# Reordering the software-pipelined pass schedule of the two graph layers, and a new layout for the stacked query and key tensors

A Trainium2 kernel in raw Bass, reviewed for correctness before it was run.

## The reference

~~~python
import numpy as np
import jax
import jax.numpy as jnp
def _softmax(x, axis=-1):
    return jax.nn.softmax(x, axis=axis)
def _gelu(x):
    return jax.nn.gelu(x, approximate=True)
def _silu(x):
    return jax.nn.silu(x)
def _sigmoid(x):
    return jax.nn.sigmoid(x)
def _layernorm(x, axis=-1, eps=1e-05):
    m = jnp.mean(x, axis=axis, keepdims=True)
    v = jnp.var(x, axis=axis, keepdims=True)
    return (x - m) / jnp.sqrt(v + eps)
def _scatter_add(tgt, idx, src, axis=0):
    return tgt.at[idx].add(src)
def _segment_sum(src, seg, n):
    return jax.ops.segment_sum(src, seg, n)
kernel_name = 'mk_adj_resnorm_d2_adj_r2_930bb2'
def setup_inputs(seed: int=0):
    np.random.seed(seed)
    _w = jnp.asarray
    def _rec_inputs():
        import jax
        import jax.numpy as jnp
        _gk = jax.random.key(seed)
        x = -0.0002422 + 1 * jax.random.normal(jax.random.fold_in(_gk, 1), (128, 128, 512), jnp.float32)
        _w = (1.0 + jnp.arange(128, dtype=jnp.float32)) ** (-0.5)
        _w = _w / _w.mean()
        _pij = jnp.clip(0.125 * _w[:, None] * _w[None, :], 0.0, 1.0)
        _a = jax.random.uniform(jax.random.fold_in(_gk, 2), (128, 128, 128)) < _pij
        adj = _a.astype(jnp.int32)
        return (x, adj)
    x, adj = _rec_inputs()
    def _L0_gnn_setup():
        import jax, jax.numpy as jnp
        import numpy as np
        IN_DIM = 512
        OUT_DIM = 512
        BATCH = 128
        NUM_OBJS = 100
        key = jax.random.key(seed)
        k1, k2, k3, k4, k5 = jax.random.split(key, 5)
        stdv = 1.0 / np.sqrt(OUT_DIM)
        feature = jax.random.normal(k1, (BATCH, NUM_OBJS, IN_DIM), dtype=jnp.float32)
        graph = jax.random.randint(k2, (BATCH, NUM_OBJS, NUM_OBJS), 0, 2, dtype=jnp.int32)
        weight = jax.random.uniform(k3, (IN_DIM, OUT_DIM), dtype=jnp.float32, minval=-stdv, maxval=stdv)
        wq = jax.random.uniform(k4, (IN_DIM, OUT_DIM), dtype=jnp.float32, minval=-stdv, maxval=stdv)
        wk = jax.random.uniform(k5, (IN_DIM, OUT_DIM), dtype=jnp.float32, minval=-stdv, maxval=stdv)
        return {'feature': feature, 'graph': graph, 'weight': weight, 'wq': wq, 'wk': wk}
    _L0_gnn_all = _L0_gnn_setup()
    _L0_gnn_in = {k: v for k, v in _L0_gnn_all.items() if k in ('weight', 'wq', 'wk')}
    del _L0_gnn_all
    def _L1_gnn_setup():
        import jax, jax.numpy as jnp
        import numpy as np
        import math
        D_MODEL = 512
        N_HEADS = 16
        D_HEAD = D_MODEL // N_HEADS
        B, S = (4, 1024)
        key = jax.random.key(seed)
        ks = jax.random.split(key, 10)
        x = jax.random.normal(ks[0], (B, S, D_MODEL), dtype=jnp.float32)
        mask = jax.random.randint(ks[1], (B, S, S), 0, 2, dtype=jnp.int32)
        eye = jnp.eye(S, dtype=jnp.int32)[None]
        mask = jnp.maximum(mask, eye)
        std = 1.0 / math.sqrt(D_MODEL)
        Wq = jax.random.normal(ks[2], (D_MODEL, D_MODEL), dtype=jnp.float32) * std
        Wk = jax.random.normal(ks[3], (D_MODEL, D_MODEL), dtype=jnp.float32) * std
        Wv = jax.random.normal(ks[4], (D_MODEL, D_MODEL), dtype=jnp.float32) * std
        Wo = jax.random.normal(ks[5], (D_MODEL, D_MODEL), dtype=jnp.float32) * std
        bq = jnp.zeros((D_MODEL,), dtype=jnp.float32)
        bk = jnp.zeros((D_MODEL,), dtype=jnp.float32)
        bv = jnp.zeros((D_MODEL,), dtype=jnp.float32)
        bo = jnp.zeros((D_MODEL,), dtype=jnp.float32)
        return {'x': x, 'mask': mask, 'Wq': Wq, 'bq': bq, 'Wk': Wk, 'bk': bk, 'Wv': Wv, 'bv': bv, 'Wo': Wo, 'bo': bo}
    _L1_gnn_all = _L1_gnn_setup()
    _L1_gnn_in = {k: v for k, v in _L1_gnn_all.items() if k in ('Wq', 'bq', 'Wk', 'bk', 'Wv', 'bv', 'Wo', 'bo')}
    del _L1_gnn_all
    return {'x': x, 'adj': adj, 'L0_gnn_weight': _L0_gnn_in['weight'], 'L0_gnn_wq': _L0_gnn_in['wq'], 'L0_gnn_wk': _L0_gnn_in['wk'], 'L1_gnn_Wq': _L1_gnn_in['Wq'], 'L1_gnn_bq': _L1_gnn_in['bq'], 'L1_gnn_Wk': _L1_gnn_in['Wk'], 'L1_gnn_bk': _L1_gnn_in['bk'], 'L1_gnn_Wv': _L1_gnn_in['Wv'], 'L1_gnn_bv': _L1_gnn_in['bv'], 'L1_gnn_Wo': _L1_gnn_in['Wo'], 'L1_gnn_bo': _L1_gnn_in['bo']}
def reference(x, adj, L0_gnn_weight, L0_gnn_wq, L0_gnn_wk, L1_gnn_Wq, L1_gnn_bq, L1_gnn_Wk, L1_gnn_bk, L1_gnn_Wv, L1_gnn_bv, L1_gnn_Wo, L1_gnn_bo):
    import jax
    import jax.numpy as jnp
    def _L0_gnn_ref(feature, graph, weight, wq, wk):
        import jax, jax.numpy as jnp
        import numpy as np
        IN_DIM = 512
        OUT_DIM = 512
        BATCH = 128
        NUM_OBJS = 100
        output = jnp.einsum('bni,io->bno', feature, weight)
        q = jnp.einsum('bni,io->bno', feature, wq)
        k = jnp.einsum('bni,io->bno', feature, wk)
        alpha = jnp.einsum('bno,bmo->bnm', q, k)
        alpha = jnp.maximum(alpha, 0.0) * (graph != 0).astype(alpha.dtype)
        alpha = jax.nn.softmax(alpha, axis=1)
        return jnp.einsum('bnm,bmo->bno', alpha, output)
    def _L1_gnn_ref(x, mask, Wq, bq, Wk, bk, Wv, bv, Wo, bo):
        import jax, jax.numpy as jnp
        import numpy as np
        import math
        D_MODEL = 512
        N_HEADS = 16
        D_HEAD = D_MODEL // N_HEADS
        B, S = (4, 1024)
        b, s, _ = x.shape
        scale = 1.0 / math.sqrt(D_HEAD)
        def heads(t):
            return t.reshape(b, s, N_HEADS, D_HEAD).transpose(0, 2, 1, 3)
        q = heads(x @ Wq + bq)
        k = heads(x @ Wk + bk)
        v = heads(x @ Wv + bv)
        scores = jnp.einsum('bhqd,bhkd->bhqk', q, k) * scale
        scores = jnp.where(mask[:, None] == 0, -jnp.inf, scores)
        attn = jax.nn.softmax(scores, axis=-1)
        out = jnp.einsum('bhqk,bhkd->bhqd', attn, v)
        out = out.transpose(0, 2, 1, 3).reshape(b, s, D_MODEL)
        return out @ Wo + bo
    x = _layernorm(x + _L0_gnn_ref(x, adj, L0_gnn_weight, L0_gnn_wq, L0_gnn_wk), axis=-1)
    x = _layernorm(x + _L1_gnn_ref(x, adj, L1_gnn_Wq, L1_gnn_bq, L1_gnn_Wk, L1_gnn_bk, L1_gnn_Wv, L1_gnn_bv, L1_gnn_Wo, L1_gnn_bo), axis=-1)
    return x
_drawn_inputs = setup_inputs
def setup_inputs(seed=0):
    import zlib
    import numpy as np
    out = dict(_drawn_inputs(seed))
    spreads = {'L1_gnn_bq': (0.0, 0.271),
     'L1_gnn_bk': (0.0, 0.8),
     'L1_gnn_bv': (0.0, 0.1),
     'L1_gnn_bo': (0.0, 0.1)}
    factors = {}
    for name, (base, spread) in spreads.items():
        noise = np.random.default_rng([zlib.crc32(name.encode()), seed]).standard_normal(out[name].shape)
        drawn = base * np.exp(spread * noise) if base else spread * noise
        out[name] = jnp.asarray(drawn.astype(out[name].dtype))
    for name, factor in factors.items():
        out[name] = (out[name] * factor).astype(out[name].dtype)
    return out
~~~

## The kernel before

This version passed the check below.

~~~python
from contextlib import ExitStack
import concourse.bass as bass
from concourse import mybir
F32 = mybir.dt.float32
F16 = mybir.dt.float16
I32 = mybir.dt.int32
ALU = mybir.AluOpType
ACT = mybir.ActivationFunctionType
AX_X = mybir.AxisListType.X
P = 128
EPS = 1e-5
HEADS = 16
DH = 32
GB = 4
KT = 4
D = KT * P
TOK = GB * P
QUADS = HEADS // 4
STEPS = GB * QUADS
X_SCALE = 8.0
W_SCALE = 32.0
PROJ = X_SCALE * W_SCALE
ALPHA_UNSCALE = 1.0 / (PROJ * X_SCALE)
P0_SCALE = 1024.0
P1_SCALE = 256.0
SCORE_UNSCALE = float(DH) ** -0.5 / (PROJ * PROJ)
MASKED = 1.0e30
SM_BUFS = 4
LATE = (2, 3)
LAST = GB - 1
def tick(s):
    out = []
    if s < STEPS:
        out.append(("S", s))
    if 0 <= s - 2 < STEPS:
        out.append(("pT", s - 2))
    if s < STEPS:
        out.append(("exp", s))
    if 0 <= s - 3 < STEPS:
        out.append(("PV", s - 3))
        if (s - 3) % QUADS == QUADS - 1:
            out.append(("o", (s - 3) // QUADS))
    return out
def pass_order():
    return [
        ("xT", 0), ("xT", 1), ("xT", 2), *tick(STEPS + 1), ("v", 2), ("adj01", 0), ("xT", 3), *tick(STEPS + 2),
        ("adjT", 0), ("adjT", 1), *tick(0),
        ("t", 0), ("oT", 3), ("x_parts", 0), *tick(1), ("t", 1), ("x_parts", 1), ("t", 2), ("x_parts", 2), *tick(2),
        ("t", 3), ("x_parts", 3), *tick(3),
        ("alpha", 0), ("alpha", 1), ("p0", 0), ("p0", 1), ("fin", 3), *tick(4), ("v", 3), ("mask_size", 0),
        ("z", 0), ("z", 1), ("z", 2), ("z", 3), ("norm1", 3), ("residual1", 3), *tick(5),
        ("g", 0), ("g", 1), ("norm0", 0), *tick(6), ("yT", 0), ("g", 2), ("norm0", 1), ("oT", 0), ("yT", 1), ("g", 3),
        ("norm0", 2), ("load_next", 0), *tick(7), ("yT", 2), ("fin", 0), ("norm0", 3), ("yT", 3), *tick(8),
        ("q", 0), ("norm1", 0), ("k", 0), *tick(9), ("q", 1), ("k", 1), *tick(10), ("q", 2), ("oT", 1), ("k", 2), *tick(11),
        ("fin", 1), ("q", 3), *tick(12), ("norm1", 1), ("k", 3), *tick(13),
        ("v", 0), *tick(14), ("v", 1), ("oT", 2), *tick(15), ("stack", 0), ("mask", 0), ("fin", 2), *tick(STEPS), ("norm1", 2),
        ("residual1", 0), ("residual1", 1), ("residual1", 2),
    ]
FRONT_STEPS = "x_parts xT adj01 adjT t alpha p0 mask_size z g norm0 yT q k stack mask load_next".split()
def age(what, k):
    if what == "v":
        return int(k in LATE)
    if what == "residual1":
        return int(k == LAST)
    if what in FRONT_STEPS:
        return 0
    late = k == LAST if what in ("o", "oT", "fin", "norm1") else (what, k) in tick(STEPS + 1) + tick(STEPS + 2)
    return 1 + int(late)
def order(lo, hi):
    return [step for step in pass_order() if lo <= age(*step) <= hi]
JOBS = [step for step in pass_order() if step[0] in ("xT", "adjT", "t", "alpha", "v", "z", "g", "yT", "q", "k")]
HI_JOBS = [step for step in JOBS if step[0] not in ("adjT", "alpha", "g")]
def count(group, per_group, k):
    reg, offset = group
    const = offset * per_group + k
    return const if reg is None else reg * per_group + const
def before(group, n):
    return (group[0], group[1] - n)
def is_at(group, n):
    return group[0] is None and group[1] == n
def graph_layers(nc, x, adj, w0, wq0, wk0, wq, bq, wk, bk, wv, bv, wo, bo, out):
    groups = x.shape[0] // GB
    x_d = x.rearrange("(g b) n d -> g b n d", b=GB)
    adj_d = adj.rearrange("(g b) n m -> g n b m", b=GB)
    out_d = out.rearrange("(g b) n d -> g b n d", b=GB)
    with ExitStack() as ctx:
        def sb(name, shape, dt=F32):
            return ctx.enter_context(nc.sbuf_tensor(name, shape, dt))
        def ps(name):
            return ctx.enter_context(nc.psum_tensor(name, [P, 512], F32))
        def sem(name):
            return ctx.enter_context(nc.semaphore(name))
        HI, LO = 0, 1
        W_A, W_0, W_Q, W_K, W_V, W_O = (sb(n, [P, 2, KT, D], F16) for n in ("W_A", "W_0", "W_Q", "W_K", "W_V", "W_O"))
        ident = sb("ident", [P, P])
        bqk = sb("bqk", [P, 2, KT])
        bvc = sb("bvc", [P, KT])
        bo_all = sb("bo_all", [P, D])
        mhalf = sb("mhalf", [P, 1])
        x_sb = sb("x_sb", [P, GB, D])
        adj_i = sb("adj_i", [P, GB, P], I32)
        adj01 = sb("adj01", [P, GB, P])
        adjT = sb("adjT", [P, GB, P])
        x_p = sb("x_p", [P, 2, GB, D], F16)
        xT = sb("xT", [P, 2, KT, TOK], F16)
        yT = sb("yT", [P, 2, KT, TOK], F16)
        bT = sb("bT", [P, 2, KT, TOK], F16)
        e0 = sb("e0", [P, GB, P])
        p0 = sb("p0", [P, 2, GB, P], F16)
        NMAX, NMAXU, SUM, INV, INVP = range(5)
        st0 = sb("st0", [P, 5, GB])
        y_sb = sb("y_sb", [P, GB, D])
        ln0 = sb("ln0", [P, GB, 10])
        qk = sb("qk", [P, 2, 2, KT, TOK], F16)
        keys = sb("keys", [P, 3, GB])
        maskb = sb("maskb", [P, GB, P])
        q_st = sb("q_st", [3 * DH, HEADS, TOK], F16)
        k_st = sb("k_st", [3 * DH, HEADS, TOK], F16)
        v_p = sb("v_p", [P, 2, GB, D], F16)
        yb = sb("yb", [P, GB, D])
        sm = sb("sm", [P, SM_BUFS, 4, P])
        nmax = sb("nmax", [P, SM_BUFS, 4])
        e1 = sb("e1", [P, 2, 4, P])
        esum = sb("esum", [P, 2, HEADS])
        einv = sb("einv", [P, HEADS])
        pT = sb("pT", [P, 2, 2, 4 * P], F16)
        o_sb = sb("o_sb", [P, D])
        oT = sb("oT", [P, 2, KT * P], F16)
        z_sb = sb("z_sb", [P, 2, D])
        ln1 = sb("ln1", [P, 2, 10])
        fbank = [ps(f"front{i}") for i in range(3)]
        s_bank, pt_bank, pv_bank, ot_bank, fin_bank = (ps(n) for n in ("s_bank", "pt_bank", "pv_bank", "ot_bank", "fin_bank"))
        w_loaded = [sem(f"w_loaded{n}") for n in range(6)]
        bias_loaded = sem("bias_loaded")
        ident_zero = sem("ident_zero")
        consts_ready = sem("consts_ready")
        turned = sem("turned")
        turned_q = sem("turned_q")
        turned_k = sem("turned_k")
        a_full = sem("a_full")
        w_hi = sem("w_hi")
        bv_ready = sem("bv_ready")
        bias_ready = sem("bias_ready")
        setup_done = sem("setup_done")
        x_loaded = sem("x_loaded")
        adj_loaded = sem("adj_loaded")
        f_full = sem("f_full")
        f_hi = sem("f_hi")
        f_free = sem("f_free")
        adj01_ready = sem("adj01_ready")
        xhi_ready = sem("xhi_ready")
        xlo_ready = sem("xlo_ready")
        a_max = sem("a_max")
        a_maxu = sem("a_maxu")
        a_exp = sem("a_exp")
        a_inv = sem("a_inv")
        a_invp = sem("a_invp")
        p0hi_ready = sem("p0hi_ready")
        p0_ready = sem("p0_ready")
        bn0 = sem("bn0")
        var0 = sem("var0")
        eps0 = sem("eps0")
        sum0 = sem("sum0")
        rstd0 = sem("rstd0")
        y_ready = sem("y_ready")
        keys_any = sem("keys_any")
        keys_inv = sem("keys_inv")
        keys_big = sem("keys_big")
        mask_ready = sem("mask_ready")
        stack_loaded = sem("stack_loaded")
        yb_ready = sem("yb_ready")
        s_full = sem("s_full")
        sm_ready = sem("sm_ready")
        nmax_ready = sem("nmax_ready")
        exp_done = sem("exp_done")
        pt_full = sem("pt_full")
        pthi_ready = sem("pthi_ready")
        pt_ready = sem("pt_ready")
        pv_done = sem("pv_done")
        einv_ready = sem("einv_ready")
        o_ready = sem("o_ready")
        ot_full = sem("ot_full")
        othi_ready = sem("othi_ready")
        ot_ready = sem("ot_ready")
        fin_full = sem("fin_full")
        z_ready = sem("z_ready")
        bn1 = sem("bn1")
        var1 = sem("var1")
        eps1 = sem("eps1")
        sum1 = sem("sum1")
        rstd1 = sem("rstd1")
        out_ready = sem("out_ready")
        out_stored = [sem(f"out_stored{n}") for n in range(2)]
        def wait(eng, s, value):
            if not (isinstance(value, int) and value <= 0):
                eng.wait_ge(s, value)
        def run_passes(eng, step):
            for p in (0, 1):
                for what, k in order(0, p):
                    step(what, k, (None, p - age(what, k)))
            with eng.Fori(2, groups) as i:
                for what, k in order(0, 2):
                    step(what, k, (i, -age(what, k)))
            for p in (0, 1):
                for what, k in order(1 + p, 2):
                    step(what, k, (None, groups + p - age(what, k)))
        def job_number(at, job, jobs=JOBS):
            n = jobs.index(job)
            late = [m for m, j in enumerate(jobs) if age(*j)]
            if is_at(at, 0):
                n += sum(m > n for m in late)
            if is_at(at, groups):
                n = late.index(n)
            return count(at, len(jobs), n)
        def jobs_done(at, *job):
            return job_number(at, job) + 1
        def his_done(at, *job):
            return job_number(at, job, HI_JOBS) + 1
        def front_bank(at, *job):
            assert len(JOBS) % len(fbank) == 0
            place = (None, 0) if is_at(at, 0) else (None, groups) if is_at(at, groups) else (None, 1)
            return fbank[job_number(place, job) % len(fbank)]
        def v_pass(g, k):
            return before(g, -age("v", k))
        def raw(parts):
            return parts.bitcast(F32).rearrange("p (t o) -> p t o", t=KT)
        raw_q0 = y_sb[:, :, :]
        raw_k0 = yb[:, :, :]
        raw_w = [raw(t[:, :, :, :].rearrange("p a b c -> p (a b c)")) for t in (x_p, v_p, yT, bT)]
        raw_o = sm[:, :, :, :].rearrange("p a b c -> p a (b c)")
        raw_w.append(raw_o)
        q0T = raw(qk[:, 0, :, :, :].rearrange("p a b c -> p (a b c)"))
        k0T = raw(qk[:, 1, :, :, :].rearrange("p a b c -> p (a b c)"))
        split = [W_0, W_Q, W_K, W_V, W_O]
        setup_bank = fbank + [s_bank, pt_bank, pv_bank, ot_bank, fin_bank]
        bv_all = o_sb[:, :].rearrange("p (t n) -> p t n", t=KT)
        SETUP = 10
        block = ctx.enter_context(nc.Block())
        @block.sync
        def _(sp):
            for n, (dst, w) in enumerate([(raw_q0, wq0), (raw_k0, wk0)]):
                sp.dma_start(dst, w.rearrange("(t p) o -> p t o", p=P)).then_inc(w_loaded[0], 16)
            for n, w in enumerate([w0, wq, wk, wv, wo]):
                sp.dma_start(raw_w[n], w.rearrange("(t p) o -> p t o", p=P)).then_inc(w_loaded[n + 1], 16)
            for dst, b in [(bqk[:, 0, :], bq), (bqk[:, 1, :], bk), (bvc[:, :], bv)]:
                sp.dma_start(dst, b.rearrange("(t p) -> p t", p=P), allow_slow_non_contiguous=True).then_inc(bias_loaded, 16)
            sp.dma_start(bo_all[:, :], bo.rearrange("(a d) -> a d", a=1).to_broadcast([P, D])).then_inc(bias_loaded, 16)
            def load(g):
                if not is_at(g, 0):
                    sp.wait_ge(f_free, jobs_done(before(g, 1), "g", GB - 1))
                for b in range(GB):
                    src = x_d[g[1] if g[0] is None else g[0]]
                    sp.dma_start(x_sb[:, b, :], src[b, :, :]).then_inc(x_loaded, 16)
                wait(sp, adj01_ready, count(g, 1, 0))
                src = adj_d[g[1] if g[0] is None else g[0]]
                sp.dma_start(adj_i[:, :, :], src).then_inc(adj_loaded, 16)
            def stack(f):
                sp.wait_ge(f_free, jobs_done(f, "k", KT - 1))
                wait(sp, s_full, count(f, STEPS, 0))
                for dst, n, parts in ((q_st, 0, (HI, LO, HI)), (k_st, 1, (HI, HI, LO))):
                    for r in range(4):
                        for row, part in enumerate(parts):
                            sp.dma_start(dst[row * DH:(row + 1) * DH, r:HEADS:4, :],
                                         qk[r * DH:(r + 1) * DH, n, part, :, :]).then_inc(stack_loaded, 16)
            def store(b, g):
                sp.wait_ge(out_ready, count(g, GB, b + 1))
                dst = out_d[g[1]] if g[0] is None else out_d[g[0] + g[1]]
                sp.dma_start(dst[b, :, :], z_sb[:, b % 2, :]).then_inc(out_stored[b % 2], 16)
            steps = [w for w in pass_order() if w[0] in ("norm1", "stack", "load_next")]
            cut = steps.index(("load_next", 0))
            def run(these, at, ages=(0, 1, 2)):
                for what, k in these:
                    if age(what, k) in ages and what == "stack":
                        stack(at)
                    elif age(what, k) in ages:
                        store(k, before(at, age(what, k)))
            early, late = steps[:cut], steps[cut + 1:]
            load((None, 0))
            load((None, 1))
            run(late, (None, 0), (0,))
            run(early, (None, 1), (0, 1))
            with sp.Fori(2, groups) as i:
                load((i, 0))
                run(late, (i, -1), (0, 1))
                run(early, (i, 0))
            run(late, (None, groups - 1), (0, 1))
            run(early + late, (None, groups), (1, 2))
            run(early + late, (None, groups + 1), (2,))
            for n in range(2):
                sp.wait_ge(out_stored[n], 16 * groups * GB // 2)
        @block.tensor
        def _(pe):
            def split_product(bank, left, right, k, of, last_inc=None):
                for n, (a, b) in enumerate([(HI, HI), (HI, LO), (LO, HI)]):
                    mm = pe.matmul(bank, left(a), right(b), start=(k == 0 and n == 0), stop=(k == of - 1 and n == 2))
                return mm
            pe.wait_ge(consts_ready, 1)
            pe.wait_ge(w_loaded[0], 32)
            for n, w in enumerate((raw_q0, raw_k0)):
                for o in range(KT):
                    for t in range(KT):
                        mm = pe.transpose(setup_bank[4 * n + o][:, t * P:(t + 1) * P], w[:, t, o * P:(o + 1) * P], ident[:, :])
                    mm.then_inc(turned, 1)
            pe.wait_ge(turned_q, KT)
            pe.wait_ge(turned_k, KT)
            for t in range(KT):
                for o in range(KT):
                    mm = pe.matmul(setup_bank[t][:, :], q0T[:, o, t * P:(t + 1) * P], k0T[:, o, :], start=(o == 0), stop=(o == KT - 1))
                mm.then_inc(a_full, 1)
            pe.wait_ge(bv_ready, KT)
            pe.wait_ge(w_loaded[5], 16)
            for t in range(KT):
                mm = pe.matmul(setup_bank[KT][:, :], bv_all[:, t, :], raw_o[:, t, :], start=(t == 0), stop=(t == KT - 1))
            mm.then_inc(a_full, 1)
            pe.wait_ge(setup_done, SETUP)
            pe.sem_inc(f_full, len(LATE))
            def step(what, k, g):
                def bank_for(at):
                    wait(pe, f_free, jobs_done(at, what, k) - len(fbank))
                    return front_bank(at, what, k)
                if what == "xT":
                    if k == 0:
                        pe.wait_ge(x_loaded, count(g, 16 * GB, 16 * GB))
                    bank = bank_for(g)
                    for n in range(GB):
                        mm = pe.transpose(bank[:, n * P:(n + 1) * P], x_sb[:, n, k * P:(k + 1) * P], ident[:, :])
                    mm.then_inc(f_full, 1)
                elif what == "adjT":
                    if k == 0:
                        pe.wait_ge(adj01_ready, count(g, 1, 1))
                    bank = bank_for(g)
                    for n in range(2):
                        mm = pe.transpose(bank[:, n * P:(n + 1) * P], adj01[:, 2 * k + n, :], ident[:, :])
                    mm.then_inc(f_full, 1)
                elif what == "t":
                    if k == 0:
                        pe.wait_ge(f_free, jobs_done(g, "xT", KT - 1))
                    bank = bank_for(g)
                    for t in range(KT):
                        mm = split_product(bank[:, :], lambda p: W_A[:, p, t, k * P:(k + 1) * P], lambda p: xT[:, p, t, :], t, KT)
                    mm.then_inc(f_full, 1)
                elif what == "alpha":
                    if k == 0:
                        pe.wait_ge(f_free, jobs_done(g, "t", KT - 1))
                    bank = bank_for(g)
                    for n in range(2):
                        tok = slice((2 * k + n) * P, (2 * k + n + 1) * P)
                        for t in range(KT):
                            mm = split_product(bank[:, n * P:(n + 1) * P], lambda p: xT[:, p, t, tok], lambda p: bT[:, p, t, tok], t, KT)
                    mm.then_inc(f_full, 1)
                elif what == "z":
                    if k == 0:
                        pe.wait_ge(p0_ready, count(g, GB, GB))
                        pe.wait_ge(xlo_ready, count(g, GB, GB))
                    bank = bank_for(g)
                    for n in range(GB):
                        mm = split_product(bank[:, n * P:(n + 1) * P], lambda p: x_p[:, p, n, k * P:(k + 1) * P], lambda p: p0[:, p, n, :], 0, 1)
                    mm.then_inc(f_full, 1)
                elif what == "g":
                    if k == 0:
                        pe.wait_ge(f_free, jobs_done(g, "z", KT - 1))
                    bank = bank_for(g)
                    for t in range(KT):
                        mm = split_product(bank[:, :], lambda p: bT[:, p, t, k * P:(k + 1) * P], lambda p: W_0[:, p, t, :], t, KT)
                    mm.then_inc(f_full, 1)
                elif what == "yT":
                    pe.wait_ge(y_ready, count(g, GB, k + 1))
                    bank = bank_for(g)
                    for t in range(KT):
                        mm = pe.transpose(bank[:, t * P:(t + 1) * P], y_sb[:, k, t * P:(t + 1) * P], ident[:, :])
                    mm.then_inc(f_full, 1)
                elif what in ("q", "k"):
                    if what == "q" and k == 0:
                        pe.wait_ge(f_free, jobs_done(g, "yT", GB - 1))
                    bank = bank_for(g)
                    w = W_Q if what == "q" else W_K
                    for t in range(KT):
                        mm = split_product(bank[:, :], lambda p: w[:, p, t, k * P:(k + 1) * P], lambda p: yT[:, p, t, :], t, KT)
                    mm.then_inc(f_full, 1)
                elif what == "v":
                    bank = bank_for(v_pass(g, k))
                    for t in range(KT):
                        mm = split_product(bank[:, :], lambda p: yT[:, p, t, k * P:(k + 1) * P], lambda p: W_V[:, p, t, :], t, KT)
                    mm.then_inc(f_full, 1)
                elif what == "S":
                    n, quad = divmod(k, QUADS)
                    if k == 0:
                        pe.wait_ge(stack_loaded, count(g, 24 * 16, 24 * 16))
                    wait(pe, sm_ready, count(g, STEPS, k))
                    for h in range(4):
                        head = 4 * quad + h
                        mm = pe.matmul(s_bank[:, h * P:(h + 1) * P], q_st[:, head, n * P:(n + 1) * P],
                                       k_st[:, head, n * P:(n + 1) * P], start=True, stop=True)
                    mm.then_inc(s_full, 1)
                elif what == "pT":
                    pe.wait_ge(exp_done, count(g, 4 * STEPS, 4 * (k + 1)))
                    wait(pe, pt_ready, count(g, STEPS, k))
                    for h in range(4):
                        mm = pe.transpose(pt_bank[:, h * P:(h + 1) * P], e1[:, k % 2, h, :], ident[:, :])
                    mm.then_inc(pt_full, 1)
                elif what == "PV":
                    n, quad = divmod(k, QUADS)
                    if k == 0:
                        pe.wait_ge(f_free, jobs_done(g, "v", LATE[0] - 1))
                    if k == LATE[0] * QUADS:
                        pe.wait_ge(f_free, jobs_done(v_pass(g, LAST), "v", LAST))
                    if quad == 0:
                        wait(pe, o_ready, count(g, GB, n))
                    pe.wait_ge(pt_ready, count(g, STEPS, k + 1))
                    for h in range(4):
                        cols = slice((4 * quad + h) * DH, (4 * quad + h + 1) * DH)
                        mm = split_product(pv_bank[:, cols], lambda p: pT[:, k % 2, p, h * P:(h + 1) * P], lambda p: v_p[:, p, n, cols], 0, 1)
                    mm.then_inc(pv_done, 1)
                elif what == "oT":
                    pe.wait_ge(o_ready, count(g, GB, k + 1))
                    wait(pe, ot_ready, count(g, GB, k))
                    for t in range(KT):
                        mm = pe.transpose(ot_bank[:, t * P:(t + 1) * P], o_sb[:, t * P:(t + 1) * P], ident[:, :])
                    mm.then_inc(ot_full, 1)
                elif what == "fin":
                    pe.wait_ge(ot_ready, count(g, GB, k + 1))
                    wait(pe, z_ready, count(g, GB, k))
                    for t in range(KT):
                        mm = split_product(fin_bank[:, :], lambda p: oT[:, p, t * P:(t + 1) * P], lambda p: W_O[:, p, t, :], t, KT)
                    mm.then_inc(fin_full, 1)
            run_passes(pe, step)
        @block.scalar
        def _(act):
            for o in range(KT):
                act.wait_ge(turned, KT + o + 1)
                act.activation(k0T[:, o, :], setup_bank[KT + o][:, :], ACT.Copy).then_inc(turned_k, 1)
            for n, w in enumerate(split):
                act.wait_ge(w_loaded[n + 1], 16)
                act.activation(w[:, HI, :, :], raw_w[n], ACT.Copy, scale=W_SCALE).then_inc(w_hi, 1)
            for t in range(KT):
                act.wait_ge(a_full, t + 1)
                act.activation(W_A[:, HI, t, :], setup_bank[t][:, :], ACT.Copy, scale=W_SCALE).then_inc(w_hi, 1)
            act.wait_ge(setup_done, SETUP)
            act.wait_ge(bias_ready, 1)
            act.sem_inc(f_hi, len(LATE))
            def step(what, k, g):
                def front_hi(dst, scale=1.0, bias=None, at=g):
                    act.wait_ge(f_full, jobs_done(at, what, k))
                    src = front_bank(at, what, k)[:, :]
                    if len(dst.shape) == 3:
                        src = src.rearrange("p (t n) -> p t n", t=KT)
                    if bias is None:
                        i = act.activation(dst, src, ACT.Copy, scale=scale)
                    else:
                        i = act.activation(dst, src, ACT.Identity, bias=bias, scale=scale)
                    i.then_inc(f_hi, 1)
                if what == "x_parts":
                    if k == 0:
                        act.wait_ge(x_loaded, count(g, 16 * GB, 16 * GB))
                        if not is_at(g, 0):
                            act.wait_ge(f_full, jobs_done(before(g, 1), "z", KT - 1))
                    act.activation(x_p[:, HI, k, :], x_sb[:, k, :], ACT.Copy).then_inc(xhi_ready, 1)
                elif what == "xT":
                    front_hi(xT[:, HI, k, :], X_SCALE)
                elif what == "t":
                    front_hi(bT[:, HI, k, :])
                elif what == "alpha":
                    act.wait_ge(a_maxu, count(g, 2, k + 1))
                    for n in (2 * k, 2 * k + 1):
                        act.activation(e0[:, n, :], e0[:, n, :], ACT.Exp, bias=st0[:, NMAXU, n:n + 1],
                                       scale=ALPHA_UNSCALE, accum_out=st0[:, SUM, n:n + 1]).then_inc(a_exp, 1)
                elif what == "p0":
                    act.wait_ge(a_invp, count(g, 2, k + 1))
                    for n in (2 * k, 2 * k + 1):
                        act.activation(p0[:, HI, n, :], e0[:, n, :], ACT.Copy, scale=st0[:, INVP, n:n + 1]).then_inc(p0hi_ready, 1)
                elif what == "z":
                    front_hi(bT[:, HI, k, :], X_SCALE / P0_SCALE)
                elif what == "yT":
                    front_hi(yT[:, HI, :, k * P:(k + 1) * P], X_SCALE)
                elif what in ("q", "k"):
                    if what == "q" and k == 0:
                        wait(act, stack_loaded, count(g, 24 * 16, 0))
                    n = int(what == "k")
                    front_hi(qk[:, n, HI, k, :], bias=bqk[:, n, k:k + 1])
                elif what == "v":
                    front_hi(v_p[:, HI, k, :], at=v_pass(g, k))
                elif what == "exp":
                    n, quad = divmod(k, QUADS)
                    act.wait_ge(nmax_ready, count(g, STEPS, k + 1))
                    wait(act, pt_full, count(g, STEPS, max(k - 1, 0)))
                    if quad == 0:
                        wait(act, einv_ready, count(g, GB, max(n - 1, 0)))
                    for h in range(4):
                        head = 4 * quad + h
                        act.activation(e1[:, k % 2, h, :], sm[:, k % SM_BUFS, h, :], ACT.Exp,
                                       bias=nmax[:, k % SM_BUFS, h:h + 1],
                                       accum_out=esum[:, n % 2, head:head + 1]).then_inc(exp_done, 1)
                elif what == "pT":
                    act.wait_ge(pt_full, count(g, STEPS, k + 1))
                    wait(act, pv_done, count(g, STEPS, max(k - 1, 0)))
                    act.activation(pT[:, k % 2, HI, :], pt_bank[:, :], ACT.Copy, scale=P1_SCALE).then_inc(pthi_ready, 1)
                elif what == "oT":
                    act.wait_ge(ot_full, count(g, GB, k + 1))
                    act.activation(oT[:, HI, :], ot_bank[:, :], ACT.Copy).then_inc(othi_ready, 1)
            run_passes(act, step)
        @block.vector
        def _(dve):
            def lo_part(dst, src, scale, hi):
                return dve.scalar_tensor_tensor(out=dst, in0=src, scalar=scale, in1=hi, op0=ALU.mult, op1=ALU.subtract)
            def two(parts):
                return parts.rearrange("p a b -> p (a b)")
            for o in range(KT):
                dve.wait_ge(turned, o + 1)
                dve.tensor_copy(q0T[:, o, :], setup_bank[o][:, :]).then_inc(turned_q, 1)
            dve.wait_ge(bias_loaded, 64)
            dve.wait_ge(consts_ready, 1)
            dve.tensor_scalar(bqk[:, :, :], bqk[:, :, :], PROJ, None, ALU.mult).then_inc(bias_ready, 1)
            for t in range(KT):
                dve.tensor_scalar(bv_all[:, t, :], ident[:, :], 0.0, bvc[:, t:t + 1], ALU.mult, ALU.add).then_inc(bv_ready, 1)
            for n, w in enumerate(split):
                dve.wait_ge(w_hi, n + 1)
                lo_part(two(w[:, LO, :, :]), two(raw_w[n]), W_SCALE, two(w[:, HI, :, :])).then_inc(setup_done, 1)
            for t in range(KT):
                dve.wait_ge(w_hi, len(split) + t + 1)
                lo_part(W_A[:, LO, t, :], setup_bank[t][:, :], W_SCALE, W_A[:, HI, t, :]).then_inc(setup_done, 1)
            dve.wait_ge(a_full, KT + 1)
            dve.tensor_tensor(bo_all[:, :], setup_bank[KT][:, :], bo_all[:, :], ALU.add).then_inc(setup_done, 1)
            dve.wait_ge(setup_done, SETUP)
            dve.sem_inc(f_free, len(LATE))
            def step(what, k, g):
                def front_lo(dst, hi, scale=1.0, at=g):
                    dve.wait_ge(f_hi, his_done(at, what, k))
                    lo_part(dst, front_bank(at, what, k)[:, :], scale, hi).then_inc(f_free, 1)
                if what == "adj01":
                    dve.wait_ge(adj_loaded, count(g, 16, 16))
                    wait(dve, mask_ready, count(g, GB, 0))
                    dve.tensor_scalar(adj01[:, :, :], adj_i[:, :, :], 0, None, ALU.not_equal).then_inc(adj01_ready, 1)
                elif what == "xT":
                    front_lo(xT[:, LO, k, :], xT[:, HI, k, :], X_SCALE)
                elif what == "adjT":
                    dve.wait_ge(f_full, jobs_done(g, what, k))
                    dve.tensor_copy(adjT[:, 2 * k:2 * k + 2, :].rearrange("p a b -> p (a b)"),
                                    front_bank(g, what, k)[:, 0:2 * P]).then_inc(f_free, 1)
                elif what == "t":
                    front_lo(bT[:, LO, k, :], bT[:, HI, k, :])
                elif what == "alpha":
                    pair = slice(2 * k, 2 * k + 2)
                    dve.wait_ge(f_full, jobs_done(g, what, k))
                    dve.wait_ge(f_free, jobs_done(g, "adjT", 1))
                    dve.scalar_tensor_tensor(out=two(e0[:, pair, :]), in0=front_bank(g, what, k)[:, 0:2 * P], scalar=0.0,
                                             in1=two(adjT[:, pair, :]), op0=ALU.max, op1=ALU.mult).then_inc(f_free, 1)
                    dve.wait_ge(f_free, jobs_done(g, what, k))
                    dve.tensor_reduce(st0[:, NMAX, pair], e0[:, pair, :], AX_X, ALU.max, negate=True).then_inc(a_max, 1)
                    dve.wait_ge(a_max, count(g, 2, k + 1))
                    dve.tensor_scalar(st0[:, NMAXU, pair], st0[:, NMAX, pair], ALPHA_UNSCALE, None, ALU.mult).then_inc(a_maxu, 1)
                elif what == "p0":
                    pair = slice(2 * k, 2 * k + 2)
                    dve.wait_ge(a_exp, count(g, GB, 2 * k + 2))
                    dve.reciprocal(st0[:, INV, pair], st0[:, SUM, pair]).then_inc(a_inv, 1)
                    dve.wait_ge(a_inv, count(g, 2, k + 1))
                    dve.tensor_scalar(st0[:, INVP, pair], st0[:, INV, pair], P0_SCALE, None, ALU.mult).then_inc(a_invp, 1)
                    dve.wait_ge(a_invp, count(g, 2, k + 1))
                    for n in (2 * k, 2 * k + 1):
                        dve.wait_ge(p0hi_ready, count(g, GB, n + 1))
                        lo_part(p0[:, LO, n, :], e0[:, n, :], st0[:, INVP, n:n + 1], p0[:, HI, n, :]).then_inc(p0_ready, 1)
                elif what == "mask_size":
                    dve.wait_ge(adj01_ready, count(g, 1, 1))
                    dve.tensor_reduce(keys[:, 0, :], adj01[:, :, :], AX_X, ALU.max).then_inc(keys_any, 1)
                    dve.wait_ge(keys_any, count(g, 1, 1))
                    dve.reciprocal(keys[:, 1, :], keys[:, 0, :]).then_inc(keys_inv, 1)
                    dve.wait_ge(keys_inv, count(g, 1, 1))
                    dve.scalar_tensor_tensor(out=keys[:, 2, :], in0=keys[:, 0, :], scalar=MASKED, in1=keys[:, 1, :],
                                             op0=ALU.mult, op1=ALU.mult).then_inc(keys_big, 1)
                elif what == "mask":
                    dve.wait_ge(keys_big, count(g, 1, 1))
                    wait(dve, sm_ready, count(g, STEPS, 0))
                    for n in range(GB):
                        dve.tensor_scalar(maskb[:, n, :], adj01[:, n, :], 1.0, keys[:, 2, n:n + 1],
                                          ALU.subtract, ALU.mult).then_inc(mask_ready, 1)
                elif what == "z":
                    front_lo(bT[:, LO, k, :], bT[:, HI, k, :], X_SCALE / P0_SCALE)
                elif what == "g":
                    dve.wait_ge(f_full, jobs_done(g, what, k))
                    wait(dve, yb_ready, count(g, GB, k + 1 - GB))
                    dve.scalar_tensor_tensor(out=y_sb[:, k, :], in0=front_bank(g, what, k)[:, :], scalar=1.0 / PROJ,
                                             in1=x_sb[:, k, :], op0=ALU.mult, op1=ALU.add).then_inc(f_free, 1)
                    dve.wait_ge(f_free, jobs_done(g, what, k))
                    dve.bn_stats(ln0[:, k, 0:6], y_sb[:, k, :]).then_inc(bn0, 1)
                    dve.wait_ge(bn0, count(g, GB, k + 1))
                    dve.memset(ln0[:, k, 8:9], EPS).then_inc(eps0, 1)
                    dve.bn_aggr(ln0[:, k, 6:8], ln0[:, k, 0:6]).then_inc(var0, 1)
                elif what == "norm0":
                    dve.wait_ge(rstd0, count(g, GB, k + 1))
                    dve.tensor_scalar(y_sb[:, k, :], y_sb[:, k, :], ln0[:, k, 6:7], ln0[:, k, 9:10],
                                      ALU.subtract, ALU.mult).then_inc(y_ready, 1)
                elif what == "yT":
                    dve.wait_ge(f_hi, his_done(g, what, k))
                    tok = slice(k * P, (k + 1) * P)
                    lo_part(yT[:, LO, :, tok], front_bank(g, what, k)[:, :].rearrange("p (t n) -> p t n", t=KT), X_SCALE,
                            yT[:, HI, :, tok]).then_inc(f_free, 1)
                elif what in ("q", "k"):
                    n = int(what == "k")
                    dve.wait_ge(f_hi, his_done(g, what, k))
                    dve.scalar_tensor_tensor(out=qk[:, n, LO, k, :], in0=front_bank(g, what, k)[:, :],
                                             scalar=bqk[:, n, k:k + 1], in1=qk[:, n, HI, k, :],
                                             op0=ALU.add, op1=ALU.subtract).then_inc(f_free, 1)
                elif what == "v":
                    front_lo(v_p[:, LO, k, :], v_p[:, HI, k, :], at=v_pass(g, k))
                elif what == "S":
                    n, quad = divmod(k, QUADS)
                    if k == 0:
                        dve.wait_ge(mask_ready, count(g, GB, GB))
                    dve.wait_ge(s_full, count(g, STEPS, k + 1))
                    wait(dve, exp_done, count(g, 4 * STEPS, max(4 * (k + 1 - SM_BUFS), 0)))
                    dve.scalar_tensor_tensor(out=sm[:, k % SM_BUFS, :, :], in0=s_bank[:, :].rearrange("p (h m) -> p h m", h=4),
                                             scalar=SCORE_UNSCALE, in1=maskb[:, n, :].unsqueeze(1).to_broadcast([P, 4, P]),
                                             op0=ALU.mult, op1=ALU.add).then_inc(sm_ready, 1)
                    dve.wait_ge(sm_ready, count(g, STEPS, k + 1))
                    dve.tensor_reduce(nmax[:, k % SM_BUFS, :], sm[:, k % SM_BUFS, :, :], AX_X, ALU.max, negate=True).then_inc(nmax_ready, 1)
                elif what == "pT":
                    dve.wait_ge(pthi_ready, count(g, STEPS, k + 1))
                    lo_part(pT[:, k % 2, LO, :], pt_bank[:, :], P1_SCALE, pT[:, k % 2, HI, :]).then_inc(pt_ready, 1)
                elif what == "o":
                    dve.wait_ge(exp_done, count(g, 4 * STEPS, HEADS * (k + 1)))
                    dve.reciprocal(einv[:, :], esum[:, k % 2, :]).then_inc(einv_ready, 1)
                    dve.wait_ge(einv_ready, count(g, GB, k + 1))
                    dve.wait_ge(pv_done, count(g, STEPS, QUADS * (k + 1)))
                    wait(dve, ot_full, count(g, GB, k))
                    dve.scalar_tensor_tensor(out=o_sb[:, :].rearrange("p (h d) -> p h d", h=HEADS),
                                             in0=pv_bank[:, :].rearrange("p (h d) -> p h d", h=HEADS),
                                             scalar=X_SCALE / (P1_SCALE * PROJ),
                                             in1=einv[:, :].unsqueeze(2).to_broadcast([P, HEADS, DH]),
                                             op0=ALU.mult, op1=ALU.mult).then_inc(o_ready, 1)
                elif what == "oT":
                    dve.wait_ge(othi_ready, count(g, GB, k + 1))
                    lo_part(oT[:, LO, :], ot_bank[:, :], 1.0, oT[:, HI, :]).then_inc(ot_ready, 1)
                elif what == "fin":
                    dve.wait_ge(fin_full, count(g, GB, k + 1))
                    dve.wait_ge(yb_ready, count(g, GB, k + 1))
                    wait(dve, out_stored[k % 2], count(g, 32, 16 * (k // 2)))
                    dve.scalar_tensor_tensor(out=z_sb[:, k % 2, :], in0=fin_bank[:, :], scalar=1.0 / PROJ,
                                             in1=yb[:, k, :], op0=ALU.mult, op1=ALU.add).then_inc(z_ready, 1)
                    dve.wait_ge(z_ready, count(g, GB, k + 1))
                    dve.bn_stats(ln1[:, k % 2, 0:6], z_sb[:, k % 2, :]).then_inc(bn1, 1)
                    dve.wait_ge(bn1, count(g, GB, k + 1))
                    dve.memset(ln1[:, k % 2, 8:9], EPS).then_inc(eps1, 1)
                    dve.bn_aggr(ln1[:, k % 2, 6:8], ln1[:, k % 2, 0:6]).then_inc(var1, 1)
                elif what == "norm1":
                    dve.wait_ge(rstd1, count(g, GB, k + 1))
                    dve.tensor_scalar(z_sb[:, k % 2, :], z_sb[:, k % 2, :], ln1[:, k % 2, 6:7], ln1[:, k % 2, 9:10],
                                      ALU.subtract, ALU.mult).then_inc(out_ready, 1)
            run_passes(dve, step)
        @block.gpsimd
        def _(pool):
            pool.memset(ident[:, :], 0.0).then_inc(ident_zero, 1)
            pool.memset(mhalf[:, :], -0.5).then_inc(ident_zero, 1)
            pool.wait_ge(ident_zero, 2)
            pool.affine_select(out=ident[:, :], in_=ident[:, :], compare_op=ALU.not_equal, fill=1.0,
                               base=0, pattern=[[-1, P]], channel_multiplier=1).then_inc(consts_ready, 1)
            pool.wait_ge(setup_done, SETUP)
            def step(what, k, g):
                def inverse_std(ln, eps_set, var_ready, eps_added, done, value):
                    pool.wait_ge(eps_set, value)
                    pool.wait_ge(var_ready, value)
                    pool.tensor_tensor(ln[:, 8:9], ln[:, 7:8], ln[:, 8:9], ALU.add).then_inc(eps_added, 1)
                    pool.wait_ge(eps_added, value)
                    pool.tensor_tensor(ln[:, 9:10], ln[:, 8:9], mhalf[:, :], ALU.pow).then_inc(done, 1)
                if what == "x_parts":
                    pool.wait_ge(xhi_ready, count(g, GB, k + 1))
                    pool.tensor_tensor(x_p[:, LO, k, :], x_sb[:, k, :], x_p[:, HI, k, :], ALU.subtract).then_inc(xlo_ready, 1)
                elif what == "g":
                    inverse_std(ln0[:, k, :], eps0, var0, sum0, rstd0, count(g, GB, k + 1))
                elif what == "fin":
                    inverse_std(ln1[:, k % 2, :], eps1, var1, sum1, rstd1, count(g, GB, k + 1))
                elif what == "residual1":
                    pool.wait_ge(y_ready, count(g, GB, k + 1))
                    wait(pool, z_ready, count(g, GB, k + 1 - GB))
                    pool.tensor_tensor(yb[:, k, :], y_sb[:, k, :], bo_all[:, :], ALU.add).then_inc(yb_ready, 1)
            run_passes(pool, step)
_INS = ["x", "adj", "L0_gnn_weight", "L0_gnn_wq", "L0_gnn_wk", "L1_gnn_Wq", "L1_gnn_bq", "L1_gnn_Wk", "L1_gnn_bk",
        "L1_gnn_Wv", "L1_gnn_bv", "L1_gnn_Wo", "L1_gnn_bo"]
def build(nc, shapes):
    args = [nc.dram_tensor(f"in_{n}", shapes[n][0], shapes[n][1], kind="ExternalInput").ap() for n in _INS]
    args.append(nc.dram_tensor("out_x", shapes["x"][0], F32, kind="ExternalOutput").ap())
    graph_layers(nc, *args)
def kernel(**inputs):
    import numpy as _np
    import concourse.bacc as _bacc
    from concourse.bass_utils import run_bass_kernel_spmd as _run
    arrays = {n: _np.ascontiguousarray(inputs[n]) for n in _INS}
    nc = _bacc.Bacc("TRN2", target_bir_lowering=False, num_devices=1)
    build(nc, {n: (a.shape, mybir.dt.from_np(a.dtype)) for n, a in arrays.items()})
    r = _run(nc, [{f"in_{n}": a for n, a in arrays.items()}], core_ids=[0])
    return r.results[0]["out_x"]
~~~

## The change

The change rearranges `pass_order()` so that the attention ticks of the previous group interleave more evenly with the front-layer matmuls of the current group. The tail tick `tick(STEPS + 1)` runs before the first transposes, `norm0` and `yT` are spread out, one value projection moves up among the `yT` steps, and `mask_size` moves to a quieter stretch. `q_st` and `k_st` become `[3 * DH, 4, KT, TOK]`, so each stacking DMA writes one contiguous block per partition instead of every fourth head. The arithmetic is meant to stay the same.

~~~diff
--- before.py
+++ after.py
@@ -42,19 +42,19 @@
             out.append(("o", (s - 3) // QUADS))
     return out
 def pass_order():
     return [
-        ("xT", 0), ("xT", 1), ("xT", 2), *tick(STEPS + 1), ("v", 2), ("adj01", 0), ("xT", 3), *tick(STEPS + 2),
-        ("adjT", 0), ("adjT", 1), *tick(0),
-        ("t", 0), ("oT", 3), ("x_parts", 0), *tick(1), ("t", 1), ("x_parts", 1), ("t", 2), ("x_parts", 2), *tick(2),
-        ("t", 3), ("x_parts", 3), *tick(3),
-        ("alpha", 0), ("alpha", 1), ("p0", 0), ("p0", 1), ("fin", 3), *tick(4), ("v", 3), ("mask_size", 0),
-        ("z", 0), ("z", 1), ("z", 2), ("z", 3), ("norm1", 3), ("residual1", 3), *tick(5),
-        ("g", 0), ("g", 1), ("norm0", 0), *tick(6), ("yT", 0), ("g", 2), ("norm0", 1), ("oT", 0), ("yT", 1), ("g", 3),
-        ("norm0", 2), ("load_next", 0), *tick(7), ("yT", 2), ("fin", 0), ("norm0", 3), ("yT", 3), *tick(8),
+        *tick(STEPS + 1), ("xT", 0), ("xT", 1), ("xT", 2), *tick(STEPS + 2), ("v", 2), ("adj01", 0), ("xT", 3),
+        ("adjT", 0), ("adjT", 1),
+        ("t", 0), ("oT", 3), ("x_parts", 0), *tick(0), ("t", 1), ("x_parts", 1), *tick(1), ("t", 2), ("x_parts", 2),
+        *tick(2), ("t", 3), ("x_parts", 3),
+        ("fin", 3), ("alpha", 0), ("alpha", 1), ("p0", 0), ("p0", 1), *tick(3), ("v", 3), *tick(4),
+        ("z", 0), ("z", 1), ("norm1", 3), ("residual1", 3), ("z", 2), ("z", 3), *tick(5),
+        ("g", 0), ("g", 1), *tick(6), ("g", 2), ("norm0", 0), ("oT", 0), ("g", 3), ("norm0", 1), ("yT", 0),
+        *tick(7), ("load_next", 0), ("fin", 0), ("norm0", 2), ("yT", 1), ("norm0", 3), ("v", 0), ("yT", 2), ("yT", 3), *tick(8),
         ("q", 0), ("norm1", 0), ("k", 0), *tick(9), ("q", 1), ("k", 1), *tick(10), ("q", 2), ("oT", 1), ("k", 2), *tick(11),
-        ("fin", 1), ("q", 3), *tick(12), ("norm1", 1), ("k", 3), *tick(13),
-        ("v", 0), *tick(14), ("v", 1), ("oT", 2), *tick(15), ("stack", 0), ("mask", 0), ("fin", 2), *tick(STEPS), ("norm1", 2),
+        ("fin", 1), ("mask_size", 0), ("q", 3), *tick(12), ("norm1", 1), ("k", 3), *tick(13),
+        ("v", 1), *tick(14), ("oT", 2), *tick(15), ("stack", 0), ("mask", 0), ("fin", 2), *tick(STEPS), ("norm1", 2),
         ("residual1", 0), ("residual1", 1), ("residual1", 2),
     ]
 FRONT_STEPS = "x_parts xT adj01 adjT t alpha p0 mask_size z g norm0 yT q k stack mask load_next".split()
 def age(what, k):
@@ -113,10 +113,10 @@
         ln0 = sb("ln0", [P, GB, 10])
         qk = sb("qk", [P, 2, 2, KT, TOK], F16)
         keys = sb("keys", [P, 3, GB])
         maskb = sb("maskb", [P, GB, P])
-        q_st = sb("q_st", [3 * DH, HEADS, TOK], F16)
-        k_st = sb("k_st", [3 * DH, HEADS, TOK], F16)
+        q_st = sb("q_st", [3 * DH, 4, KT, TOK], F16)
+        k_st = sb("k_st", [3 * DH, 4, KT, TOK], F16)
         v_p = sb("v_p", [P, 2, GB, D], F16)
         yb = sb("yb", [P, GB, D])
         sm = sb("sm", [P, SM_BUFS, 4, P])
         nmax = sb("nmax", [P, SM_BUFS, 4])
@@ -259,9 +259,9 @@
                 wait(sp, s_full, count(f, STEPS, 0))
                 for dst, n, parts in ((q_st, 0, (HI, LO, HI)), (k_st, 1, (HI, HI, LO))):
                     for r in range(4):
                         for row, part in enumerate(parts):
-                            sp.dma_start(dst[row * DH:(row + 1) * DH, r:HEADS:4, :],
+                            sp.dma_start(dst[row * DH:(row + 1) * DH, r, :, :],
                                          qk[r * DH:(r + 1) * DH, n, part, :, :]).then_inc(stack_loaded, 16)
             def store(b, g):
                 sp.wait_ge(out_ready, count(g, GB, b + 1))
                 dst = out_d[g[1]] if g[0] is None else out_d[g[0] + g[1]]
@@ -387,11 +387,10 @@
                     if k == 0:
                         pe.wait_ge(stack_loaded, count(g, 24 * 16, 24 * 16))
                     wait(pe, sm_ready, count(g, STEPS, k))
                     for h in range(4):
-                        head = 4 * quad + h
-                        mm = pe.matmul(s_bank[:, h * P:(h + 1) * P], q_st[:, head, n * P:(n + 1) * P],
-                                       k_st[:, head, n * P:(n + 1) * P], start=True, stop=True)
+                        mm = pe.matmul(s_bank[:, h * P:(h + 1) * P], q_st[:, h, quad, n * P:(n + 1) * P],
+                                       k_st[:, h, quad, n * P:(n + 1) * P], start=True, stop=True)
                     mm.then_inc(s_full, 1)
                 elif what == "pT":
                     pe.wait_ge(exp_done, count(g, 4 * STEPS, 4 * (k + 1)))
                     wait(pe, pt_ready, count(g, STEPS, k))
~~~

## The check

The check is the build for the chip, then a run in the instruction-level simulator with its race detector on. The run must end, and the outputs must be finite and agree with the reference within bounds. The ways it can end:

A. it passes
B. a data race: two accesses to the same memory (SBUF, PSUM or DRAM) that nothing orders, a PSUM bank conflict among them
C. a semaphore race: a wait that different increments can meet, or an increment or clear that is not ordered with a wait and can change what the wait sees
D. deadlock or hang: instructions wait on each other for ever, whether the build finds the cycle, the simulator stops, or the run times out
E. NaN or inf turns up in an output or on the way
F. wrong values: finite, but they differ from the reference by more than the check allows
G. a read of memory that was never written or still holds another tile's data, or an access out of bounds
H. the build refuses the kernel: no space, an operand or instruction that the hardware rules do not allow, or a check of the builder such as low-precision accumulation
I. the chip stops the program with an error

## The review, before the run

All five engines walk the same `pass_order()`, so a move is safe only if every consumer still waits for its producer. Several of those waits were implied by the old order rather than written in the step.

**Least trusted: `("v", 0)` between `("yT", 1)` and `("yT", 2)`.**
The PE step reads `yT[:, p, t, k * P:(k + 1) * P]`, which for k = 0 is token block 0, both HI and LO. ScalarE writes HI in step `yT 0` and VectorE writes LO there, then increments `f_free`. The `v` step has one wait, inside `bank_for`: `wait(pe, f_free, jobs_done(at, what, k) - len(fbank))`. That wait exists for the PSUM bank, not for `yT`.

In the old order `v 0` came after `q 0`, whose `pe.wait_ge(f_free, jobs_done(g, "yT", GB - 1))` covered all of `yT`. Now `q 0` comes after `v 0`.

Counting the new JOBS list: g0..g3 are 18..21, yT0 is 22, yT1 is 23, v0 is 24, yT2 and yT3 are 25 and 26, q0 is 27. There are 36 jobs, so the modulo assertion holds. `v 0` waits for 25 − 3 = 22 in its pass, which means g3 has finished. Completion of `yT 0` is 23, so the wait is one short.

The other PE waits between the `yT 0` transposes and `v 0` could close the gap:
- `S 7` needs `sm_ready` 7, from VectorE's tick 6.
- `pT 5` needs `exp_done` 24 and `pt_ready` 5; `PV 4` needs `o_ready` 1 and `pt_ready` 5. All are met by work no later than tick 6.
- `fin 0` needs `ot_ready` 1 from `oT 0`, and the older `z_ready`.
- `yT 1` needs `y_ready` 2, from `norm0 1`, and `f_free` 21.

VectorE runs `norm0 1` immediately before its `yT 0` `lo_part`. The newest VectorE fact PE holds is therefore the instruction just before the LO write. No wait carries ScalarE's HI write of block 0 to PE either.

The read of `yT` block 0 is unordered with both writes, in every pass from pass 0. In pass 0 the ticks and `fin 0` are absent, so only the `yT 1` transposes separate them. Timing may well give good values, but a race detector should object.

**Checked and found safe**
- `v_p` block 0 overwritten earlier: the previous group's PV 0..3 run in ticks 3..6, before `v 0` in PE order, and ScalarE writes only after `v 0`'s `f_full`. `v 1` follows PV 4..7 (ticks 7..10).
- `v 2` and `v 3`: they read `yT` before the new pass's `yT 0`. PV 8 still waits for `v 3`.
- Stack layout: the old slice put (r, kt) at head r + 4·kt; the new index is `[h, quad]` with head 4·quad + h. Shapes match at [32, 4, 512], and 24 DMAs still match `24 * 16`.
- `stack` still waits for `k 3` and all earlier S matmuls.
- Tail ticks: pT 15, PV 14, PV 15 and o 3 still precede tick 0, so `esum`, `e1`, `pT` and `pv_bank` are drained by `einv_ready`, `pt_full`, `pv_done` and `o_ready`.
- `mask_size` later: it still precedes `mask`, and `adj01` is rewritten only after `wait(dve, mask_ready, ...)`.
- `x_sb` reload still waits for `g 3`. SP's order of stores, load and stack is unchanged.
- `residual1 3` follows `fin 3` and precedes `g 3`, so the `yb`, `y_sb` and `z_sb` chains have no cycle.
- PSUM front banks: job numbers stay contiguous, including the skipped late jobs in pass 0 and the two in the drain. A bank is reused only after its `f_free`.
- Deadlock: each wait names a step earlier in the common order or an earlier pass; no cycle found.
- Numerics, dtypes and scales are untouched.

Chances: A 6%, B 87%, C 1%, D 2%, E 1%, F 2%, G 1%, H 0%, I 0%.

Forecast: B.

## The result

The version failed with a data race.

~~~text
RaceCondition: Single-core race (core 0)
READ(yT) without proper synchronization with prior op WRITE(yT) which is Activation instruction #38, but this READ is only synchronized with Activation instructions through #37.
Prior Instruction I-3227 : ACT Activation wait:S[f_full]>=23 out=[dt.float16@yT_set:[[4096, 128], [512, 4], [1, 128]]] in=[dt.float32@front1_set:[[512, 128], [1, 512]], 0, 8, 0] func=ActivationFunctionType.Copy  update:S[f_hi]++1
Current Instruction I-563 :  PE Matmult wait:S[f_free]>=22 out=[dt.float32@front0_set:[[512, 128], [1, 512]]] in=[dt.float16@W_V_set:[[4096, 128], [1, 512]], dt.float16@yT_set:[[4096, 128], [1, 128]]] start_tensor_calc=True stop_tensor_calc=False tile_size=(128, 128) tile_position=(0, 0) 
~~~

## The repair

A later version passed the same check. Against the failing version:

~~~diff
--- before.py
+++ after.py
@@ -378,6 +378,8 @@
                         mm = split_product(bank[:, :], lambda p: w[:, p, t, k * P:(k + 1) * P], lambda p: yT[:, p, t, :], t, KT)
                     mm.then_inc(f_full, 1)
                 elif what == "v":
+                    if k not in LATE:
+                        pe.wait_ge(f_free, jobs_done(g, "yT", k))
                     bank = bank_for(v_pass(g, k))
                     for t in range(KT):
                         mm = split_product(bank[:, :], lambda p: yT[:, p, t, k * P:(k + 1) * P], lambda p: W_V[:, p, t, :], t, KT)
~~~

## Why

**The fault.** The new `pass_order()` puts `("v", 0)` between `("yT", 1)` and `("yT", 2)`, ahead of `("q", 0)`. The PE step for `v` reads `yT[:, p, t, k * P:(k + 1) * P]`, which for k = 0 is the block that step `yT 0` writes. ScalarE writes its HI part through `front_hi(yT[:, HI, :, k * P:(k + 1) * P], X_SCALE)`. VectorE then writes its LO part and increments `f_free`.

The `v` step had no wait naming `yT`. In the old order `("v", 0)` ran after `q 0`, whose `pe.wait_ge(f_free, jobs_done(g, "yT", GB - 1))` covered the whole tensor. The move lost that cover. What remained was the wait for a free PSUM bank in `bank_for`.

**The arithmetic.** In the new job list `g 3` is 21, `yT 0` is 22, `yT 1` is 23 and `v 0` is 24. Both late `v` jobs come earlier in the list, so pass 0 adds nothing to these numbers.
- `bank_for` waits for 25 − 3 = 22, the printed `wait:S[f_free]>=22`. This constant belongs to pass 0; pass 1 would give 58.
- 24 mod 3 is 0, which is `front0_set`, the printed output.
- The writer waits for `f_full` 23 and reads bank 22 mod 3 = 1. These are the printed `wait:S[f_full]>=23` and `front1_set`, so it is the HI write of `yT 0`.
- `f_free` reaches 23 only when the LO write of `yT 0` is done. The PE wait is one short.

The instruction number agrees. ScalarE issues 4 + 5 + 4 = 13 activations in setup. Pass 0 then has 4 for `xT`, 8 for `t` and `x_parts`, 4 for `alpha`, 4 for `p0` and 4 for `z`, making 37. The next, #38, is the HI write of `yT 0`. Value 22 proves `g 3` finished, which carries ScalarE's `z 3`, #37, and nothing newer.

In pass 0 the PE runs the transposes of `yT 0` and `yT 1`, then `v 0`. `yT 1` waits for `y_ready` 2 and `f_free` 21, neither of which follows the HI write. The reported matmul has `start_tensor_calc=True`, so it is the first of `v 0`, which reads the HI part.

**The repair.** The lines that remove the fault are `if k not in LATE:` and `pe.wait_ge(f_free, jobs_done(g, "yT", k))`. For `v 0` in pass 0 the wait becomes 23. All step increments of `f_free` come from VectorE in job order, and the LO write of `yT 0` itself waits for `f_hi` from the HI write. Value 23 therefore means both parts have landed. This is a true ordering, not a silenced report. The PE issues the `yT 0` transposes before it waits, so no cycle arises.

For `v 1`, job 35, the new wait adds nothing: its bank wait of 33 and the earlier `q 0` wait already cover block 1. The late `v` jobs are skipped because they run in the next pass, after `q 0` has waited for all of `yT`.

The new layout of `q_st` and `k_st`, the moved ticks and the later `mask_size` are unchanged in the version that passed, and none of them reads or writes `yT`.

**Not settled.** The tool stopped at one pair. By the code the LO write of block 0 was equally unordered, and the same gap existed in later passes; neither was reported. The values the failing version would have produced are not shown.

## On a chip

It could do harm on a chip. The page "Trainium Architecture — The Big Picture" in the Trainium skill says that engines run independently and that unsynchronised access to the same memory is a real hazard; if the PE got there first it would multiply old bytes of `yT`, which by the code are staged `wk` weights in pass 0 and the previous group's activations later. Whether the PE would win that race is not shown, as nothing was run on a chip.

## The review in hindsight

The review was right in both cause and letter. The deciding step was to treat `wait(pe, f_free, jobs_done(at, what, k) - len(fbank))` as a wait for the PSUM bank and ask what ordered the read of `yT`. It then numbered the jobs and found "`v 0` waits for 25 − 3 = 22" against 23 for `yT 0`. The tool printed that 22.

It also named the lost cover, the `q 0` wait that `v 0` used to follow. It closed the other routes too, listing what `S 7`, `pT 5`, `PV 4`, `fin 0` and `yT 1` carry to the PE, so the forecast did not rest on the one count alone. It noted that in pass 0 "only the `yT 1` transposes separate them", and the constant in the message places the reported pair in pass 0. The parts it called safe stand unchanged in the version that passed.

## What to carry to other kernels

When steps of a hand-synchronised schedule are reordered, list for each moved step every tensor it reads or writes and find the wait that covers it. A wait made by an earlier step stops covering once the mover passes that step. A wait for a free buffer in a ring of n vouches at most for jobs n or more places back; here the producer was two places back in a ring of three. Put the wait for the data in the step that reads it, as the repair does.
